# A change to a kernel

A Trainium2 kernel in raw Bass. Each change is traced through the code before it is run; then its result is given, and at the end why.

## The inputs

From the reference program:

~~~python
kernel_name = 'mk_adaln_ffn_d4_seqx_r4_18e123'
~~~

The reference program's inputs, by name, type and shape:

~~~text
x: float32 [8, 512, 256]
cond_1024: float32 [8, 256]
L0_cond_Wz: float32 [512, 256]
L0_cond_bz: float32 [256]
L0_cond_Wr: float32 [512, 256]
L0_cond_br: float32 [256]
L0_cond_Wh: float32 [512, 256]
L0_cond_bh: float32 [256]
L0_cond_Wp: float32 [256, 256]
L0_cond_bp: float32 [256]
L0_ffn_gate_w: float32 [256, 8]
L0_ffn_gate_b: float32 [8]
L0_ffn_w1: float32 [8, 256, 1024]
L0_ffn_b1: float32 [8, 1024]
L0_ffn_w2: float32 [8, 1024, 256]
L0_ffn_b2: float32 [8, 256]
L1_cond_router_W: float32 [512, 8]
L1_cond_router_bias: float32 [8]
L1_cond_w1: float32 [256, 512]
L1_cond_w3: float32 [256, 512]
L1_cond_w2: float32 [512, 256]
L1_cond_W1e: float32 [8, 256, 256]
L1_cond_W2e: float32 [8, 256, 256]
L1_ffn_w1: float32 [8, 256, 128]
L1_ffn_b1: float32 [8, 128]
L1_ffn_w2: float32 [8, 128, 256]
L1_ffn_b2: float32 [8, 256]
L1_ffn_centroids: float32 [8, 256]
L1_ffn_w_route: float32 [8, 256]
L2_cond_conv_b: float32 [256]
L2_cond_Wp: float32 [256, 128]
L2_cond_bp: float32 [128]
L2_cond_Ws: float32 [256, 64]
L2_cond_bs: float32 [64]
L2_cond_A_log: float32 [64]
L2_cond_dt_log: float32 [64]
L2_cond_Wo: float32 [64, 256]
L2_cond_bo: float32 [256]
L2_ffn_wf: float32 [256, 256]
L2_ffn_uf: float32 [256, 256]
L2_ffn_bf: float32 [256]
L2_ffn_wi: float32 [256, 256]
L2_ffn_ui: float32 [256, 256]
L2_ffn_bi: float32 [256]
L2_ffn_wc: float32 [256, 256]
L2_ffn_uc: float32 [256, 256]
L2_ffn_bc: float32 [256]
L2_ffn_wo: float32 [256, 256]
L2_ffn_uo: float32 [256, 256]
L2_ffn_bo: float32 [256]
L2_ffn_in_c: float32 [256]
L3_cond_weight: float32 [256, 256]
L3_ffn_w_router: float32 [256]
L3_ffn_W1: float32 [256, 1024]
L3_ffn_b1: float32 [1024]
L3_ffn_W2: float32 [1024, 256]
L3_ffn_b2: float32 [256]
~~~

## The kernel

This version passes the check below. Parts that the changes do not touch are left out, as marked.

~~~python
from contextlib import ExitStack
import numpy as np
import concourse.bass as bass
from concourse import mybir
F32 = mybir.dt.float32
F16 = mybir.dt.float16
U32 = mybir.dt.uint32
ALU = mybir.AluOpType
ACT = mybir.ActivationFunctionType
AX_X = mybir.AxisListType.X
P = 128
B, T, D = 8, 512, 256
KD = D // P
NTOK = B * T
STEPS = 16
TURNS = T // STEPS
CHUNK = 4
HSCALE = 256.0
WSCALE = 256.0
GSCALE = HSCALE * WSCALE
E = 8
RING = 4
TILE = 512
NTILE = NTOK // TILE
NSUB = TILE // P
FAR = -3.0e38
F0 = 1024 // P
FS = 512 // P
FE = 256 // P
N1C = FS + E * FE
NBLK = NTOK // P
F3 = 1024 // P
ET = 256
NET = (2 * NTOK // ET + E - 1 + 1) // 2 * 2
SLOTS = NET * ET
GRING = 4
TOPK3 = T // 2
NS = 64
def build_program(nc, t, out, stop=None, dbg=None):
    ctx = ExitStack()
    with ctx:
        def sb(name, shape, dt=F32):
            return ctx.enter_context(nc.sbuf_tensor(name, shape, dt))
        def sem(name):
            return ctx.enter_context(nc.semaphore(name))
        XT = sb("XT", [P, KD, NTOK])
        HT = sb("HT", [P, KD, NTOK])
        WA = sb("WA", [P, 8192])
        WB = sb("WB", [P, 11264])
        GB = sb("GB", [P, 8192])
        ident = sb("ident", [P, P])
        ones = sb("ones", [P, P])
        condrow = sb("condrow", [B, D])
        condT = sb("condT", [P, KD, B])
        banks = [ctx.enter_context(nc.psum_tensor(f"bank{i}", [P, 512], F32)) for i in range(8)]
        xstage = GB[:, 0:2048].rearrange("p (n s d) -> p n s d", n=2, s=4)
        wx = WB[:, 0:1536].rearrange("p (g k m) -> p g k m", g=3, k=KD)
        wraw = WB[:, 1536:3584].rearrange("p (g k m) -> p g k m", g=4, k=KD)
        wpart = WB[:, 4096:6144].bitcast(F16).rearrange("p (g n k m) -> p g n k m", g=4, n=2, k=KD)
        gbias = sb("gbias", [1, 4, D])
# ... lines 61 to 66 left out
        ES = ET // P
# ... lines 68 to 81 left out
        xg = nc.dram_tensor("tile_rows", [SLOTS, D], F32, kind="Internal").ap()
        yg = nc.dram_tensor("expert_rows", [SLOTS, D], F32, kind="Internal").ap()
        RL = 17
# ... lines 85 to 92 left out
        def rt(i, n=E):
            o = i * NBLK * E
            return GB[:, o:o + NBLK * n].rearrange("p (b n) -> p b n", n=n)
# ... lines 96 to 100 left out
        NMAX = NTOK // ET
# ... lines 102 to 147 left out
        before = GB[:, 0:1024].bitcast(F16).rearrange("p (s c) -> p s c", s=NSUB)
# ... lines 149 to 158 left out
        gdram = [nc.dram_tensor(f"gates{i}", [E, NTOK], F32, kind="Internal").ap() for i in range(3)]
# ... lines 160 to 163 left out
        hpart = sb("hpart", [P, 2, KD * B], F16)
        rhpart = sb("rhpart", [P, 2, KD * B], F16)
        rfull = sb("rfull", [P, KD * B])
        gate_r = sb("gate_r", [P, KD * B])
        gate_z = sb("gate_z", [P, KD * B])
        cand = sb("cand", [P, KD * B])
# ... lines 170 to 183 left out
        r_psum, z_psum, c_psum, p_psum = (sem(f"{n}_psum") for n in "rzcp")
        r_ready, z_ready, c_ready, p_ready = (sem(f"{n}_ready") for n in "rzcp")
        rh_part, rh_full = sem("rh_part"), sem("rh_full")
# ... lines 187 to 239 left out
        MOVED = 32 * NBLK // GRING
        LAG = 2
        STAGES = ["gru", "L0", "L1c", "L1", "L2c", "L2", "L3c", "L3"]
        def upto(stage):
            return stop is None or STAGES.index(stage) <= STAGES.index(stop)
        def cols(j, n=TILE):
            return bass.ds(j * TILE, n)
        def cols_of(b):
            return bass.ds(b * P, P)
        class Link:
            def __init__(self, eng, link_sem):
                self.eng, self.sem, self.n = eng, link_sem, 0
            def __call__(self, ins):
                ins.then_inc(self.sem, 1)
                self.n += 1
                self.eng.wait_ge(self.sem, self.n)
        NSPLIT = 4 * 3 + 4
        block = ctx.enter_context(nc.Block())
        @block.sync
        def _(sp):
# ... lines 260 to 262 left out
            sp.dma_start(condrow[:], t["cond_1024"]).then_inc(gru_b_loaded, 16)
            for g, n in enumerate(("Wr", "Wz", "Wh")):
                w = t["L0_cond_" + n].rearrange("(k p) m -> p k m", p=P)
                sp.dma_start(wx[:, g], w[:, 0:KD]).then_inc(gru_w_loaded, 16)
                sp.dma_start(wraw[:, g], w[:, KD:]).then_inc(gru_w_loaded, 16)
            sp.dma_start(wraw[:, 3], t["L0_cond_Wp"].rearrange("(k p) m -> p k m", p=P)).then_inc(gru_w_loaded, 16)
            for g, n in enumerate(("br", "bz", "bh", "bp")):
                sp.dma_start(gbias[0:1, g], t["L0_cond_" + n].rearrange("(a m) -> a m", a=1)).then_inc(gru_b_loaded, 16)
            with sp.Fori(1, B // 2) as j2:
                for i in range(2):
                    sp.wait_ge(x_stage_free, j2 * 2 + i - 1)
                    sp.dma_start(xstage[:, i], xrows[:, bass.ds(j2 * 2 + i, 1)]).then_inc(x_loaded[i], 16)
            def column(dst, src):
                return sp.dma_start(dst, src, allow_slow_non_contiguous=True)
            def load_expert(i, e):
                one = bass.ds(e, 1)
                sp.dma_start(w0_up[i], t["L0_ffn_w1"].rearrange("e (k p) f -> p e k f", p=P)[:, one]).then_inc(w0_loaded[i], 16)
                sp.dma_start(w0_down[i], t["L0_ffn_w2"].rearrange("e (f p) d -> p e f d", p=P)[:, one]).then_inc(w0_loaded[i], 16)
                column(b0_up[:, i], t["L0_ffn_b1"].rearrange("e (f p) -> p e f", p=P)[:, one]).then_inc(w0_loaded[i], 16)
                sp.dma_start(b0_row[:, i], t["L0_ffn_b2"][one].partition_broadcast(P)).then_inc(w0_loaded[i], 16)
# ... lines 283 to 291 left out
            sp.dma_start(v2b[:], t["L1_ffn_b2"]).then_inc(rw_loaded, 16)
            halves = lambda name: t[name].rearrange("(k p) -> p k", p=P)
            col = lambda name, a, n: t[name].rearrange("(p a) -> p a", a=1)[a:a + n]
            column(cb2[:], halves("L2_cond_conv_b")).then_inc(w2s_loaded, 16)
            column(bo2[:], halves("L2_cond_bo")).then_inc(w2s_loaded, 16)
            for i, (name, a) in enumerate((("L2_cond_A_log", 0), ("L2_cond_dt_log", 0), ("L2_cond_bp", 0),
                                           ("L2_cond_bp", NS), ("L2_cond_bs", 0))):
                column(small2[:, i:i + 1], col(name, a, NS)).then_inc(w2s_loaded, 16)
            for g, name in enumerate(("bf", "bi", "bc", "bo")):
                column(gb2[:, g], halves("L2_ffn_" + name)).then_inc(w2s_loaded, 16)
            column(cinit[:], halves("L2_ffn_in_c")).then_inc(w2s_loaded, 16)
# ... lines 303 to 305 left out
            def finish(src, waits):
                for sm, v in waits:
                    sp.wait_ge(sm, v)
                sp.dma_start(dbg, src).then_inc(dbg_done, 16)
                sp.wait_ge(dbg_done, 16)
# ... lines 311 to 314 left out
            if stop == "gru":
                finish(HT[:], [(hist_copied, 2 * TURNS + 2)])
                return
            def load_tile(i, n, wait):
                if wait:
                    sp.wait_ge(xgT_psum, n - 1)
                sp.dma_start(xrow[:, i], xg.rearrange("(n s p) d -> p n s d", p=P, s=ES)[:, bass.ds(n, 1)]).then_inc(xrow_loaded[i], 16)
                if wait:
                    sp.wait_ge(ffn[0]["out_free"], n)
                load_expert(i, sp.value_load(etab[0:1, bass.ds(n, 1)], min_val=0, max_val=E - 1))
            sp.wait_ge(etab_ready, 1)
            for q in range(GRING):
                sp.wait_ge(moved[q], MOVED)
            for i in range(2):
                load_tile(i, i, False)
            with sp.Fori(1, NET // 2) as n2:
                for i in range(2):
                    load_tile(i, n2 * 2 + i, True)
            sp.wait_ge(ffn[0]["out_free"], NET + 1)
            for dst, name in ((wsh1, "w1"), (wsh3, "w3"), (wsh2, "w2")):
# ... lines 335 to 337 left out
            def store_gates(l):
                sp.wait_ge(gT_ready, 2 * l)
                rows = gdram[l].rearrange("e (g q c) -> q e g c", q=NSUB, c=P)
                for q in range(NSUB):
                    sp.dma_start(rows[q], gT[q * E:(q + 1) * E]).then_inc(gates_stored, 16)
                sp.wait_ge(gates_stored, 16 * NSUB * l)
            def load_gates(l, i, j):
                src = gdram[l][:, cols(j)]
                sp.dma_start(g1[:, i], src.partition_broadcast(P)).then_inc(g_loaded[i], 16)
                if l == 2:
                    sp.dma_start(g1T[:, i], src).then_inc(g_loaded[i], 16)
# ... lines 349 to 352 left out
            sp.dma_start(v2, t["L1_ffn_w2"].rearrange("e p d -> p e d")).then_inc(w1f_loaded, 16)
            for g, name in enumerate(("wf", "wi", "wc", "wo", "uf", "ui", "uc", "uo")):
                sp.dma_start(uraw[:, g], t["L2_ffn_" + name].rearrange("(k p) m -> p k m", p=P)).then_inc(uraw_loaded, 16)
            for l, f in ((1, 1), (2, 2)):
# ... lines 357 to 383 left out
            with sp.Fori(0, B) as j:
                sp.wait_ge(otok_ready, j * 2 + 6)
                sp.dma_start(orows[:, bass.ds(j, 1)], otok).then_inc(stored, 16)
            sp.wait_ge(stored, B * 16 + 32)
        @block.gpsimd
        def _(pool):
            nc.gpsimd.memset(ident[:], 0.0).then_inc(ident_zero, 1)
            nc.gpsimd.memset(ones[:], 1.0).then_inc(const_ready, 1)
            for e in range(E):
                nc.gpsimd.memset(prefer[:, e:e + 1], float(E - e)).then_inc(prefer_ready, 1)
# ... lines 394 to 407 left out
            hview = HT[:].rearrange("p k (b t) -> p t k b", b=B)
            with pool.Fori(0, TURNS) as it:
                for half in range(2):
                    n = STEPS // 2
                    pool.wait_ge(h_full, it * STEPS + (half + 1) * n)
                    nc.gpsimd.tensor_tensor(hview[:, bass.ds(it * STEPS + half * n, n)],
                                            hist[:, half * n:(half + 1) * n].rearrange("p s (k b) -> p s k b", k=KD),
                                            unscale[:], ALU.mult).then_inc(hist_copied, 1)
            if not upto("L0"):
                return
            pool.wait_ge(slots_ready, 2)
            pool.wait_ge(xg_zeroed, 16 * (SLOTS * D // P // 4096))
            for b in range(NBLK):
                q = b % GRING
                pool.wait_ge(row_ready, b + 1)
                for c in range(2):
                    nc.gpsimd.indirect_dma_start(xg, bass.IndirectOffsetOnAxis(ap=slots[:, c, b:b + 1], axis=0),
                                                 hrow[:, q], None).then_inc(moved[q], 16)
            yrows = yg.rearrange("(n s p) d -> p n s d", p=P, s=ES)
            with pool.Fori(0, NET // 2) as n2:
                for i in range(2):
                    pool.wait_ge(ffn[0]["out_free"], n2 * 2 + i + 2)
                    nc.gpsimd.dma_start(yrows[:, bass.ds(n2 * 2 + i, 1)], yrow[:, i]).then_inc(yrow_stored[i], 16)
            for i in range(2):
                pool.wait_ge(yrow_stored[i], 16 * (NET // 2))
            pool.sem_inc(crow_ready, GRING)
            for b in range(NBLK):
                q = b % GRING
                pool.wait_ge(crow_ready, b + 1)
                for c in range(2):
                    nc.gpsimd.indirect_dma_start(grow[:, q, c], None, yg,
                                                 bass.IndirectOffsetOnAxis(ap=slots[:, c, b:b + 1], axis=0)).then_inc(moved[q], 16)
            if upto("L2"):
                pool.sem_inc(o2_added, 4)
                with pool.Fori(0, NTILE // 2) as j2:
                    for i in range(2):
                        for m in range(KD):
                            n = j2 * 4 + i * 2 + m
                            pool.wait_ge(o2_tanh, n + 1)
                            x_t = XT[:, m, cols(j2 * 2 + i)]
                            nc.gpsimd.tensor_tensor(x_t, x_t, y2[:, i, m], ALU.add).then_inc(o2_added, 1)
            if upto("L3"):
                pool.wait_ge(o2_added, 2 * B + 4)
                nc.gpsimd.memset(before[:], 1.0).then_inc(before_ready, 1)
                nc.gpsimd.memset(o3[:, 1], 0.0).then_inc(before_ready, 1)
                pool.wait_ge(before_ready, 2)
                nc.gpsimd.affine_select(out=before, in_=before, compare_op=ALU.is_gt, fill=0.0, base=0,
                                        pattern=[[-P, NSUB], [1, TILE]], channel_multiplier=-1).then_inc(before_ready, 1)
        @block.scalar
        def _(act):
            act.sem_inc(xT_copied[1], 1)
            xv = XT[:]
            with act.Fori(0, B) as j:
                act.wait_ge(xT_psum[1], j + 1)
                nc.scalar.copy(xv[:, 1, bass.ds(j * T, T)], banks[5][:]).then_inc(xT_copied[1], 1)
            bank = {"r": banks[0], "z": banks[1], "c": banks[2]}
            def gate_in(b, s):
                return b[:, 0:2 * STEPS * B].rearrange("p (m c) -> p m c", m=KD)[:, :, s * B:(s + 1) * B]
            def flat(x):
                return x[:].rearrange("p (k b) -> p k b", k=KD)
            with act.Fori(0, TURNS) as it:
                for s in range(STEPS):
                    n = it * STEPS + s + 1
                    act.wait_ge(r_psum, n)
                    nc.scalar.activation(flat(gate_r), gate_in(bank["r"], s), ACT.Tanh, scale=0.5 / GSCALE).then_inc(r_ready, 1)
                    act.wait_ge(z_psum, n)
                    nc.scalar.activation(flat(gate_z), gate_in(bank["z"], s), ACT.Tanh, scale=0.5 / GSCALE).then_inc(z_ready, 1)
                    act.wait_ge(c_psum, n)
                    nc.scalar.activation(flat(cand), gate_in(bank["c"], s), ACT.Tanh, scale=1.0 / GSCALE).then_inc(c_ready, 1)
                    if (s + 1) % CHUNK == 0:
                        q = s // CHUNK
                        act.wait_ge(p_psum, it * (STEPS // CHUNK) + q + 1)
                        pin = banks[3][:, 0:KD * (STEPS // CHUNK) * B].rearrange("p (m c) -> p m c", m=KD)
                        nc.scalar.activation(flat(entry), pin[:, :, q * B:(q + 1) * B], ACT.Tanh, scale=1.0 / GSCALE).then_inc(p_ready, 1)
            if not upto("L0"):
                return
            link = Link(act, ac)
            def routing_copies(l, first, square=None):
                for g in range(NTILE):
                    act.wait_ge(logit_psum, first + g + 1)
                    if square and g + 4 < NTILE:
                        square(g + 4)
                    if g >= 2:
                        act.wait_ge(logit_turned, first + g - 1)
                    n = RL if l == 2 else E
                    dst, src = logitT[0:n, g % 2], banks[6 + g % 2][0:n]
                    if l == 0:
                        i = nc.scalar.activation(dst, src, ACT.Identity, bias=rbias0[:])
                    elif l == 1:
                        i = nc.scalar.activation(dst, src, ACT.Sigmoid, bias=rcol[:, g:g + 1])
                    else:
                        i = nc.scalar.activation(dst, src, ACT.Identity)
                    i.then_inc(logitT_ready, 1)
            def gates_copy(l):
                for h in range(2):
                    act.wait_ge(gT_psum, 2 * l + h - 1)
                    nc.scalar.copy(gT[:, h * 4:h * 4 + 4], banks[6 + h][0:NSUB * E].rearrange("p (g c) -> p g c", c=P)
                                   ).then_inc(gT_ready, 1)
            def hidden(S, n, count, func, bias, done):
                act.wait_ge(S["up_psum"], count + 1)
                act.wait_ge(S["hid_used"], count + 1)
                nc.scalar.activation(hid[:, n], banks[n][:], func, bias=bias).then_inc(S[done], 1)
            act.wait_ge(rw_loaded, 9 * 16)
            routing_copies(0, 0)
            act.wait_ge(exp_in, 1)
            nc.scalar.activation(r_y, r_x, ACT.Exp).then_inc(exp_done, 1)
            act.wait_ge(xg_zeroed, 16 * (SLOTS * D // P // 4096))
            for b in range(NBLK):
                q = b % GRING
                act.wait_ge(row_psum, b + 1)
                if b >= GRING:
                    act.wait_ge(moved[q], 32 * (b // GRING))
                nc.scalar.copy(hrow[:, q], banks[q][:, 0:D]).then_inc(row_ready, 1)
            act.sem_inc(ffn[0]["hid_ready"], RING)
            S = ffn[0]
            with act.Fori(0, NET // 2) as n2:
                for i in range(2):
                    act.wait_ge(w0_loaded[i], n2 * 64 + 64)
                    for f in range(F0):
                        count = (n2 * 2 + i) * F0 + f
# ... lines 528 to 540 left out
            with act.Fori(0, NTILE) as j:
                for f in range(FS):
                    act.wait_ge(ffn[1]["up_psum"], j * NU1 + 2 * f + 1)
                    act.wait_ge(ffn[1]["hid_used"], j * N1C + f + 1)
                    nc.scalar.activation(hid[:, f % RING], banks[2 * f % RING][:], ACT.Tanh, scale=0.5).then_inc(ffn[1]["act_hid"], 1)
                for f in range(FS, N1C):
                    act.wait_ge(ffn[1]["up_psum"], j * NU1 + FS + f + 1)
# ... lines 548 to 553 left out
            def square(g):
                for k in range(KD):
                    i = nc.scalar.activation(sqt[:, g % 4, k], HT[:, k, g * TILE:(g + 1) * TILE], ACT.Square)
                i.then_inc(sq_ready, 1)
# ... lines 558 to 572 left out
            link(nc.scalar.activation(small2[:, 5:7], small2[:, 0:2], ACT.Abs))
            link(nc.scalar.activation(small2[:, 5:7], small2[:, 5:7], ACT.Exp, scale=-1.0))
            nc.scalar.activation(small2[:, 5:7], small2[:, 5:7], ACT.Ln, bias=1.0).then_inc(param_log, 1)
            act.sem_inc(ssm_taken[1], 1)
            with act.Fori(0, B) as j:
                act.wait_ge(p2_psum, j * 3 + 2 + 6)
                nc.scalar.activation(ssm_c[:, cols(j)], banks[1][0:NS], ACT.Tanh, bias=small2[:, 3:4]).then_inc(ssm_taken[1], 1)
            act.wait_ge(ssm_taken[0], B + 1)
            link(nc.scalar.activation(ssm[:], ssm_b[:], ACT.Abs))
            link(nc.scalar.activation(ssm[:], ssm[:], ACT.Exp, scale=-1.0))
            nc.scalar.activation(ssm[:], ssm[:], ACT.Ln, bias=1.0).then_inc(softplus_log, 1)
            for j in range(B):
# ... lines 585 to 593 left out
            with act.Fori(0, B) as j:
                for h in range(2):
                    for g in range(3):
                        act.wait_ge(gate2_psum, j * 6 + h * 3 + g + 1)
                        for m in range(KD):
                            i = nc.scalar.activation(lstm[:, h, g, m], banks[h * 3 + g][:, m * 256:(m + 1) * 256], ACT.Tanh,
                                                     scale=0.5 if g < 2 else 1.0, bias=gb2[:, g, m:m + 1])
                        i.then_inc(gate2_ready, 1)
            for m in range(KD):
                act.wait_ge(cpart_psum, m + 1)
                nc.scalar.activation(cpart[:, m], banks[6 + m][:], ACT.Identity, bias=gb2[:, 3, m:m + 1]).then_inc(cpart_ready, 1)
            with act.Fori(0, B // 2) as j2:
                for i in range(2):
                    for m in range(KD):
                        act.wait_ge(o2_sum, j2 * 4 + i * 2 + m + 1 + 4)
                        nc.scalar.activation(y2[:, i, m], y2[:, i, m], ACT.Tanh).then_inc(o2_tanh, 1)
            if not upto("L3c"):
                return
# ... lines 612 to 615 left out
            with act.Fori(0, B) as j:
                for m in range(KD):
                    act.wait_ge(c3_psum, j * 2 + m + 1 + 4)
                    nc.scalar.activation(HT[:, m, cols(j)], banks[m][:], ACT.Identity, scale=d3[:, m, bass.ds(j, 1)]).then_inc(c3_ready, 1)
            if not upto("L3"):
                return
            S = ffn[3]
            act.sem_inc(S["hid_ready"], RING)
            act.sem_inc(otok_ready, 2)
            with act.Fori(0, B) as j:
# ... lines 626 to 628 left out
                act.wait_ge(s3_row, j + 1)
                nc.scalar.activation(th3, srow, ACT.Tanh, scale=0.5).then_inc(s3_th, 1)
                for f in range(F3):
                    hidden(S, f % RING, j * F3 + f, ACT.Gelu_apprx_tanh, b3_up[:, f:f + 1], "hid_ready")
# ... lines 633 to 643 left out
        def _(dve):
            dve.sem_inc(xT_copied[0], 1)
            with dve.Fori(0, B) as j:
                dve.wait_ge(xT_psum[0], j + 1)
                nc.vector.tensor_copy(XT[:, 0, bass.ds(j * T, T)], banks[4][:]).then_inc(xT_copied[0], 1)
            dve.wait_ge(gru_w_loaded, 7 * 16)
            done = 0
# ... lines 651 to 659 left out
            for g in range(3):
                nc.vector.tensor_scalar(wx[:, g], wx[:, g], GSCALE, None, ALU.mult).then_inc(wsplit, 1)
            dve.wait_ge(gru_b_loaded, 5 * 16)
            nc.vector.tensor_scalar(gbias[:], gbias[:], GSCALE, None, ALU.mult).then_inc(wsplit, 1)
            dve.wait_ge(condT_psum, 1)
            nc.vector.tensor_copy(condT[:].rearrange("p k b -> p (k b)"), banks[6][:, 0:KD * B]).then_inc(condT_ready, 1)
            nc.vector.tensor_copy(entry[:], banks[6][:, 0:KD * B]).then_inc(p_ready, 1)
            def split_entry(n):
                dve.wait_ge(p_ready, n)
                nc.vector.tensor_scalar(hpart[:, 0], entry[:], HSCALE, None, ALU.mult).then_inc(e_part, 1)
                nc.vector.tensor_scalar(entry_s[:], entry[:], HSCALE, None, ALU.mult).then_inc(e_full, 1)
                dve.wait_ge(e_full, n)
                nc.vector.tensor_tensor(hpart[:, 1], entry_s[:], hpart[:, 0], ALU.subtract).then_inc(e_part, 1)
            NP = STEPS // CHUNK
            split_entry(1)
            with dve.Fori(0, TURNS) as it:
                for s in range(STEPS):
                    n = it * STEPS + s
                    h = entry_s[:] if s % CHUNK == 0 else hist[:, s - 1]
                    dve.wait_ge(r_ready, n + 1)
                    nc.vector.scalar_tensor_tensor(rhpart[:, 0], gate_r[:], 1.0, h, ALU.add, ALU.mult).then_inc(rh_part, 1)
                    nc.vector.scalar_tensor_tensor(rfull[:], gate_r[:], 1.0, h, ALU.add, ALU.mult).then_inc(rh_full, 1)
                    dve.wait_ge(rh_full, n + 1)
                    nc.vector.tensor_tensor(rhpart[:, 1], rfull[:], rhpart[:, 0], ALU.subtract).then_inc(rh_part, 1)
                    dve.wait_ge(z_ready, n + 1)
                    nc.vector.tensor_scalar(keep[:], gate_z[:], -0.5, 0.5, ALU.mult, ALU.add).then_inc(keep_ready, 1)
                    dve.wait_ge(keep_ready, n + 1)
                    nc.vector.tensor_tensor(keep_h[:], keep[:], h, ALU.mult).then_inc(keep_h_ready, 1)
                    if s % (STEPS // 2) == 0:
                        dve.wait_ge(hist_copied, it * 2 + 1 + s // (STEPS // 2))
                    dve.wait_ge(c_ready, n + 1)
                    nc.vector.scalar_tensor_tensor(upd[:], gate_z[:], 1.0, cand[:], ALU.add, ALU.mult).then_inc(upd_ready, 1)
                    dve.wait_ge(upd_ready, n + 1)
                    nc.vector.scalar_tensor_tensor(hpart[:, 0], upd[:], 0.5 * HSCALE, keep_h[:], ALU.mult, ALU.add).then_inc(h_part, 1)
                    nc.vector.scalar_tensor_tensor(hist[:, s], upd[:], 0.5 * HSCALE, keep_h[:], ALU.mult, ALU.add).then_inc(h_full, 1)
                    dve.wait_ge(h_full, n + 1)
                    nc.vector.tensor_tensor(hpart[:, 1], hist[:, s], hpart[:, 0], ALU.subtract).then_inc(h_part, 1)
                    if (s + 1) % CHUNK == 0:
                        split_entry(it * NP + (s // CHUNK + 2))
            if not upto("L0"):
                return
            link = Link(dve, vc)
            V = nc.vector
            wide = lambda x: x.to_broadcast([P, NBLK, E])
            pref = prefer[:].rearrange("p (a e) -> p a e", a=1).to_broadcast([P, NBLK, E])
            def top2(x):
                for m, p, mask in ((r_m1, r_p1, r_mask1), (r_m2, r_p2, r_mask2)):
                    link(V.tensor_reduce(m, x, AX_X, ALU.max))
                    link(V.tensor_tensor(r_eq, x, wide(m), ALU.is_equal))
                    link(V.tensor_tensor(r_tmp, r_eq, pref, ALU.mult))
                    link(V.tensor_reduce(p, r_tmp, AX_X, ALU.max))
                    link(V.tensor_tensor(mask, r_tmp, wide(p), ALU.is_equal))
                    if m is r_m1:
                        link(V.scalar_tensor_tensor(r_sel, mask, FAR, x, ALU.mult, ALU.add))
                        x = r_sel
            def take_logits(l, dst, n):
                dve.wait_ge(logit_turned, (l + 1) * NTILE)
                half = NBLK // 2
                for h, bank in ((0, banks[5]), (1, banks[4])):
                    link(V.tensor_copy(dst[:, h * half:(h + 1) * half], bank[:, 0:half * n].rearrange("p (b n) -> p b n", n=n)))
            dve.wait_ge(prefer_ready, E + 8)
            take_logits(0, r_log, E)
# ... lines 722 to 728 left out
            link(V.tensor_tensor(g_2, g_1, r_y, ALU.mult))
            by_expert = lambda x: x.rearrange("p (b e) -> p e b", e=E)
            by_block = lambda x: x.rearrange("p e b -> p b e")
            dve.wait_ge(prefix_psum, 1)
# ... lines 733 to 759 left out
            S = ffn[0]
            dve.sem_inc(S["out_free"], 1)
            dve.wait_ge(xgT_psum, 1)
            flat = lambda x: x.rearrange("p k c -> p (k c)")
            V.tensor_copy(flat(xgT[:, 0]), banks[6][:]).then_inc(xgT_ready, 1)
            def tile_rows(i, n, n2, first=False, last=False):
                if not last:
                    dve.wait_ge(xgT_psum, n + 2)
                    V.tensor_copy(flat(xgT[:, 1 - i]), banks[6][:]).then_inc(xgT_ready, 1)
                dve.wait_ge(w0_loaded[i], n2 * 64 + 64)
                if not first:
                    dve.wait_ge(yrow_stored[i], n2 * 16)
                dve.wait_ge(S["hid_used"], n * F0 + 2 * F0)
                for m in range(ES):
                    ins = V.tensor_tensor(yrow[:, i, m], banks[4 + m][:, 0:D], b0_row[:, i], ALU.add)
                ins.then_inc(S["out_free"], 1)
# ... lines 776 to 782 left out
            with dve.Fori(0, NBLK // GRING) as b4:
                for q in range(GRING):
                    b = b4 * GRING + q
                    dve.wait_ge(moved[q], MOVED + b4 * 32 + 32)
                    V.tensor_scalar(crow[:, q], grow[:, q, 0], gk[:, 0, bass.ds(b, 1)], None, ALU.mult).then_inc(weighted, 1)
                    dve.wait_ge(weighted, b + 1)
                    V.scalar_tensor_tensor(crow[:, q], grow[:, q, 1], gk[:, 1, bass.ds(b, 1)], crow[:, q], ALU.mult, ALU.add
# ... lines 790 to 825 left out
            S = ffn[1]
# ... lines 827 to 867 left out
            S = ffn[2]
# ... lines 869 to 971 left out
            for k in range(KD):
                V.tensor_scalar(wr3b[:, k], ones[:], wr3[:, k:k + 1], None, ALU.mult).then_inc(d3_in, 1)
            dve.wait_ge(d3_psum, 1)
            link(V.tensor_scalar(d3[:].rearrange("p k b -> p (k b)"), banks[6][:, 0:KD * B], 1e-8, None, ALU.add))
            V.reciprocal(d3[:], d3[:]).then_inc(d3_recip, 1)
            dve.wait_ge(o2_added, 2 * B + 4)
            with dve.Fori(0, B // 2) as j2:
                for i in range(2):
                    j = j2 * 2 + i
                    dve.wait_ge(c3_psum, j * 2 + 2)
                    for k in range(KD):
                        V.tensor_scalar(hid[:, 2 * i + k], XT[:, k, cols(j)], ys3[:, k, bass.ds(j, 1)], None, ALU.mult).then_inc(xs3_ready, 1)
            if not upto("L3"):
                return
            S = ffn[3]
# ... lines 987 to 999 left out
                    for s in range(NSUB):
                        V.tensor_scalar(beats[:, 0, s], srow, scol[:, s:s + 1], None, ALU.is_lt)
                        ins = V.scalar_tensor_tensor(beats[:, 1, s], srow, scol[:, s:s + 1], before[:, s], ALU.is_equal, ALU.mult)
                    ins.then_inc(beats_ready, 1)
                    dve.wait_ge(rank_psum, j + 1)
                    V.tensor_scalar(mask3, banks[7][:], float(TOPK3), None, ALU.is_lt).then_inc(mask_ready, 1)
                    dve.wait_ge(mask_ready, j + 1)
                    dve.wait_ge(s3_th, j + 1)
                    V.scalar_tensor_tensor(gate3, th3, 1.0, mask3, ALU.add, ALU.mult).then_inc(rank_taken, 1)
                    dve.wait_ge(rank_taken, j + 2)
                    dve.wait_ge(S["hid_used"], (j + 1) * F3 + RING)
                    dve.wait_ge(o3_psum, j * 2 + 2)
                    for m in range(KD):
                        ins = V.scalar_tensor_tensor(o3[:, i, m], banks[4 + m][:], b3_down[:, m:m + 1], gate3, ALU.add, ALU.mult)
                    ins.then_inc(S["out_free"], 1)
                    dve.wait_ge(S["out_free"], j + 2)
                    V.scalar_tensor_tensor(o3[:, i], o3[:, i], 0.5, XT[:, :, cols(j)], ALU.mult, ALU.add).then_inc(o3_part, 1)
                    dve.wait_ge(o3_part, j + 1)
                    V.tensor_tensor(o3[:, i], o3[:, i], HT[:, :, cols(j)], ALU.add).then_inc(o3_ready, 1)
        @block.tensor
        def _(pe):
            pe.wait_ge(const_ready, 2)
            with pe.Fori(0, B // 2) as j2:
                for i in range(2):
                    pe.wait_ge(x_loaded[i], j2 * 16 + 16)
                    for k in range(KD):
                        pe.wait_ge(xT_copied[k], j2 * 2 + i + 1)
                        for s in range(4):
                            last = nc.tensor.transpose(banks[4 + k][:, s * P:(s + 1) * P],
                                                       xstage[:, i, s, k * P:(k + 1) * P], ident[:])
                        last.then_inc(xT_psum[k], 1)
                    last = nc.tensor.transpose(banks[7][0:P, 0:P], ident[:], ident[:])
                    last.then_inc(x_stage_free, 1)
            pe.wait_ge(gru_b_loaded, 5 * 16)
            for k in range(KD):
                last = nc.tensor.transpose(banks[6][:, k * B:(k + 1) * B], condrow[:, k * P:(k + 1) * P], ident[0:B, 0:B])
            last.then_inc(condT_psum, 1)
            for k in range(KD):
                pe.wait_ge(xT_copied[k], B + 1)
            pe.wait_ge(gru_w_loaded, 7 * 16)
            pe.wait_ge(gru_b_loaded, 5 * 16)
            pe.wait_ge(wsplit, NSPLIT)
            xview = XT[:].rearrange("p k (b t) -> p k t b", b=B)
            NP = STEPS // CHUNK
            W = STEPS * B
            def project(bank, g, it):
                for m in range(KD):
                    o = bank[:, m * W:(m + 1) * W]
                    nc.tensor.matmul(o, gbias[0:1, g, m * P:(m + 1) * P], ones[0:1, 0:W], start=m == 0, stop=False,
                                     skip_group_check=True)
                    for k in range(KD):
                        nc.tensor.matmul(o, wx[:, g, k, m * P:(m + 1) * P], xview[:, k, bass.ds(it * STEPS, STEPS)],
                                         start=False, stop=False, skip_group_check=True)
            def recur(bank, g, width, s, part, wait):
                for a in range(2):
                    if wait:
                        wait(a)
                    for m in range(KD):
                        for k in range(KD):
                            for w in range(2 - a):
                                last = nc.tensor.matmul(bank[:, m * width + s * B:m * width + (s + 1) * B],
                                                        wpart[:, g, w, k, m * P:(m + 1) * P],
                                                        part[:, a, k * B:(k + 1) * B],
                                                        start=False, stop=True, skip_group_check=True)
                return last
            with pe.Fori(0, TURNS) as it:
                project(banks[0], 0, it)
                for s in range(STEPS):
                    n = it * STEPS + s
                    if s % CHUNK == 0:
                        wait = lambda a: pe.wait_ge(e_part, (it * NP + s // CHUNK) * 2 + a + 1)
                    else:
                        wait = lambda a: pe.wait_ge(h_part, (n - 1) * 2 + a + 1)
                    recur(banks[0], 0, W, s, hpart, wait).then_inc(r_psum, 1)
                    if s == 0:
                        project(banks[1], 1, it)
                    recur(banks[1], 1, W, s, hpart, None).then_inc(z_psum, 1)
                    if s == 0:
                        project(banks[2], 2, it)
                        for m in range(KD):
                            nc.tensor.matmul(banks[3][:, m * NP * B:(m + 1) * NP * B], gbias[0:1, 3, m * P:(m + 1) * P],
                                             ones[0:1, 0:NP * B], start=m == 0, stop=False, skip_group_check=True)
                    recur(banks[2], 2, W, s, rhpart, lambda a: pe.wait_ge(rh_part, n * 2 + a + 1)).then_inc(c_psum, 1)
                    if (s + 1) % CHUNK == 0:
                        recur(banks[3], 3, NP * B, s // CHUNK, hpart,
                              lambda a: pe.wait_ge(h_part, n * 2 + a + 1)).then_inc(p_psum, 1)
            if not upto("L0"):
                return
            pe.wait_ge(hist_copied, 2 * TURNS + 2)
            def logits(l, src, n, first, square=None):
                for g in range(NTILE + 1):
                    if g < NTILE:
                        if g >= 2:
                            pe.wait_ge(logitT_ready, first + g - 1)
                        o = banks[6 + g % 2][0:n]
                        for k in range(KD):
                            last = nc.tensor.matmul(o, rw[:, l, k, 0:n], src[:, k, g * TILE:(g + 1) * TILE],
                                                    start=k == 0, stop=k == KD - 1 and square is None)
                        if square is not None:
                            pe.wait_ge(sq_ready, g + 1)
                            for k in range(KD):
                                last = nc.tensor.matmul(o, rsq[:, k], square[:, g % 4, k], start=False, stop=k == KD - 1)
                        last.then_inc(logit_psum, 1)
                    if g >= 1:
                        h = g - 1
                        pe.wait_ge(logitT_ready, first + h + 1)
                        for q in range(NSUB):
                            b = h * NSUB + q
                            half = NBLK // 2
                            o = (banks[5], banks[4])[b // half][:, b % half * n:(b % half + 1) * n]
                            last = nc.tensor.transpose(o, logitT[0:n, h % 2, q * P:(q + 1) * P], ident[0:n, 0:n])
                        last.then_inc(logit_turned, 1)
            def turn_gates(l):
                pe.wait_ge(gates_ready, l)
                flat_w = r_w.rearrange("p b e -> p (b e)")
                for g in range(NTILE):
                    w = NSUB * E
                    last = nc.tensor.transpose(banks[6 + g // 4][0:w, g % 4 * P:(g % 4 + 1) * P], flat_w[:, g * w:(g + 1) * w], ident[:])
                    if g % 4 == 3:
                        last.then_inc(gT_psum, 1)
            def ffn_tile(S, n, src, up, down, j, out_extra=None):
                c0 = j * n
                for f in range(n + LAG):
                    if f < n:
                        pe.wait_ge(S["hid_ready"], c0 + f + 1)
                        for k in range(KD):
                            last = nc.tensor.matmul(banks[f % RING][:], up(f, k), src(k), start=k == 0, stop=k == KD - 1)
                        last.then_inc(S["up_psum"], 1)
                    h = f - LAG
                    if h == 0:
                        pe.wait_ge(S["out_free"], j + 1)
                        if out_extra:
                            out_extra()
                    if h >= 0:
                        pe.wait_ge(S["hid_ready"], c0 + h + 1 + RING)
# ... lines 1135 to 1137 left out
                        last.then_inc(S["hid_used"], 1)
            half_of = lambda m: slice(m * P, (m + 1) * P)
            pe.wait_ge(rw_loaded, 9 * 16)
            logits(0, HT, E, 0)
            pe.wait_ge(masks_ready, 1)
            flat_w = r_w.rearrange("p b e -> p (b e)")
            nc.tensor.matmul(banks[6][:, 0:NBLK * E], strict[:], flat_w, start=True, stop=True)
            nc.tensor.matmul(banks[7][:, 0:NBLK * E], ones[:], flat_w, start=True, stop=True).then_inc(prefix_psum, 1)
            for b in range(NBLK):
                if b >= GRING:
# ... lines 1148 to 1151 left out
            S = ffn[0]
            pe.sem_inc(S["hid_used"], F0)
            def turn_tile(i, n2):
                pe.wait_ge(xrow_loaded[i], n2 * 16 + 16)
                for k in range(KD):
                    for s in range(ES):
                        last = nc.tensor.transpose(banks[6][:, k * ET + s * P:k * ET + (s + 1) * P], xrow[:, i, s, half_of(k)], ident[:])
                last.then_inc(xgT_psum, 1)
# ... lines 1160 to 1182 left out
            with pe.Fori(0, NET // 2 - 1) as n2:
                for i in range(2):
                    expert_tile(i, n2 * 2 + i, False, n2)
            for i in range(2):
                expert_tile(i, NET - 2 + i, i == 1, NET // 2 - 1)
# ... lines 1188 to 1209 left out
            S = ffn[1]
            pe.sem_inc(S["hid_used"], RING)
            with pe.Fori(0, NTILE) as j:
                def chunk_of(u):
                    return u // 2 if u < 2 * FS else u - FS
# ... lines 1215 to 1227 left out
                def down_chunk(h):
                    if h == 0:
                        pe.wait_ge(S["out_free"], j + 1)
                    pe.wait_ge(S["hid_ready"], j * N1C + h + 1 + RING)
                    for m in range(KD):
                        if h < FS:
                            w = wsh2[:, h, half_of(m)]
                        else:
                            e, f = divmod(h - FS, FE)
                            w = w2e[:, e, f, half_of(m)]
                        last = nc.tensor.matmul(banks[4 + m][:], w, hid[:, h % RING], start=h == 0, stop=h == N1C - 1)
                    last.then_inc(S["hid_used"], 1)
# ... lines 1240 to 1254 left out
            S = ffn[2]
            pe.sem_inc(S["hid_used"], RING)
            with pe.Fori(0, NTILE // 2) as j2:
                for i in range(2):
                    j = j2 * 2 + i
                    def bias_sum():
                        pe.wait_ge(g_loaded[i], G2 + j2 * 32 + 32)
                        for m in range(KD):
                            nc.tensor.matmul(banks[4 + m][:], v2b[:, half_of(m)], g1T[:, i], start=True, stop=False)
                    ffn_tile(S, E, lambda k: HT[:, k, cols(j)], lambda f, k: v1[:, f, k], lambda h, m: v2[:, h, half_of(m)], j,
                             bias_sum)
            if not upto("L2c"):
# ... lines 1267 to 1270 left out
            with pe.Fori(0, B // 2) as j2:
                for i in range(2):
                    j = j2 * 2 + i
                    pe.wait_ge(conv_ready, j + 1)
                    for x, w in enumerate((wp2[:, :, 0:NS], wp2[:, :, NS:2 * NS], ws2)):
                        pe.wait_ge(ssm_taken[x], j + 1)
                        for k in range(KD):
# ... lines 1278 to 1280 left out
            for j in range(B):
                pe.wait_ge(ssm_y, j + 1)
                for m in range(KD):
                    n = j * KD + m
                    if n >= 4:
                        pe.wait_ge(z_ready2, n - 3)
                    nc.tensor.matmul(banks[n % 4][:], wo2[:, half_of(m)], ssm_b[:, j * TILE:(j + 1) * TILE], start=True, stop=True
                                     ).then_inc(y_psum, 1)
            if not upto("L2"):
# ... lines 1290 to 1301 left out
            with pe.Fori(0, B) as j:
                for h in range(2):
                    n = j * 2 + h
                    for part in range(2):
                        if part:
                            pe.wait_ge(cell_ready, n + 1)
                        for g in range(3):
                            if not part:
                                pe.wait_ge(gate2_ready, n * 3 + g + 1)
                            for m in range(KD):
                                for k in range(KD):
                                    src = c2[:, k, h * 256:(h + 1) * 256] if part else HT[:, k, bass.ds(j * TILE + h * 256, 256)]
                                    last = nc.tensor.matmul(banks[h * 3 + g][:, m * 256:(m + 1) * 256],
                                                            uT[:, g + 4 * part, k, half_of(m)], src,
                                                            start=not part and m == 0 and k == 0, stop=part == 1, skip_group_check=True)
                            if part:
                                last.then_inc(gate2_psum, 1)
# ... lines 1319 to 1352 left out
            S = ffn[3]
# ... lines 1354 to 1357 left out
            def turn_out(h, n, slot):
                for s in (2 * h, 2 * h + 1):
                    for m in range(KD):
                        last = nc.tensor.transpose(banks[6][:, (s % 2) * D + m * P:(s % 2) * D + (m + 1) * P],
                                                   o3[:, slot, m, s * P:(s + 1) * P], ident[:])
                last.then_inc(o3_psum, 1)
# ... lines 1364 to 1388 left out
_OUT_SHAPE = (B, T, D)
def kernel(**inputs):
    from concourse import bacc as _bacc
    from concourse.bass_utils import run_bass_kernel_spmd as _run
    nc = _bacc.Bacc("TRN2", target_bir_lowering=False, num_devices=1)
    arrays, t = {}, {}
    for name, a in inputs.items():
        a = np.ascontiguousarray(a)
        arrays[f"in_{name}"] = a
        t[name] = nc.dram_tensor(f"in_{name}", a.shape, mybir.dt.from_np(a.dtype), kind="ExternalInput").ap()
    out = nc.dram_tensor("out_0", _OUT_SHAPE, F32, kind="ExternalOutput").ap()
    build_program(nc, t, out)
    return _run(nc, [arrays], core_ids=[0]).results[0]["out_0"]
~~~

## The check

Each version is built for the chip and then run in the instruction-level simulator with its race detector on. The run must end, and the outputs must be finite and agree with the reference within bounds. A version can fail by a data race, a semaphore race, a deadlock, NaN or inf, wrong values, a read of memory that it has not written, or a refusal by the build. The simulator fills memory that was never written with NaN and refuses most reads of bytes that still belong to an earlier tile.

## Change 1, to the kernel above

~~~diff
--- before.py
+++ after.py
@@ -460,25 +460,27 @@
             with act.Fori(0, B) as j:
                 act.wait_ge(xT_psum[1], j + 1)
                 nc.scalar.copy(xv[:, 1, bass.ds(j * T, T)], banks[5][:]).then_inc(xT_copied[1], 1)
-            bank = {"r": banks[0], "z": banks[1], "c": banks[2]}
             def gate_in(b, s):
                 return b[:, 0:2 * STEPS * B].rearrange("p (m c) -> p m c", m=KD)[:, :, s * B:(s + 1) * B]
             def flat(x):
                 return x[:].rearrange("p (k b) -> p k b", k=KD)
-            with act.Fori(0, TURNS) as it:
+            def gru_turn(it, r_bank, z_bank, c_bank, p_bank):
                 for s in range(STEPS):
                     n = it * STEPS + s + 1
                     act.wait_ge(r_psum, n)
-                    nc.scalar.activation(flat(gate_r), gate_in(bank["r"], s), ACT.Tanh, scale=0.5 / GSCALE).then_inc(r_ready, 1)
+                    nc.scalar.activation(flat(gate_r), gate_in(r_bank, s), ACT.Tanh, scale=0.5 / GSCALE).then_inc(r_ready, 1)
                     act.wait_ge(z_psum, n)
-                    nc.scalar.activation(flat(gate_z), gate_in(bank["z"], s), ACT.Tanh, scale=0.5 / GSCALE).then_inc(z_ready, 1)
+                    nc.scalar.activation(flat(gate_z), gate_in(z_bank, s), ACT.Tanh, scale=0.5 / GSCALE).then_inc(z_ready, 1)
                     act.wait_ge(c_psum, n)
-                    nc.scalar.activation(flat(cand), gate_in(bank["c"], s), ACT.Tanh, scale=1.0 / GSCALE).then_inc(c_ready, 1)
+                    nc.scalar.activation(flat(cand), gate_in(c_bank, s), ACT.Tanh, scale=1.0 / GSCALE).then_inc(c_ready, 1)
                     if (s + 1) % CHUNK == 0:
                         q = s // CHUNK
                         act.wait_ge(p_psum, it * (STEPS // CHUNK) + q + 1)
-                        pin = banks[3][:, 0:KD * (STEPS // CHUNK) * B].rearrange("p (m c) -> p m c", m=KD)
+                        pin = p_bank[:, 0:KD * (STEPS // CHUNK) * B].rearrange("p (m c) -> p m c", m=KD)
                         nc.scalar.activation(flat(entry), pin[:, :, q * B:(q + 1) * B], ACT.Tanh, scale=1.0 / GSCALE).then_inc(p_ready, 1)
+            with act.Fori(0, TURNS // 2) as it2:
+                for turn in range(2):
+                    gru_turn(it2 * 2 + turn, *banks[turn * 4:turn * 4 + 4])
             if not upto("L0"):
                 return
             link = Link(act, ac)
@@ -1042,14 +1044,21 @@
             xview = XT[:].rearrange("p k (b t) -> p k t b", b=B)
             NP = STEPS // CHUNK
             W = STEPS * B
-            def project(bank, g, it):
+            def projections(it, r_bank, z_bank, c_bank, p_bank):
+                for g, bank in enumerate((r_bank, z_bank, c_bank)):
+                    for m in range(KD):
+                        o = bank[:, m * W:(m + 1) * W]
+                        nc.tensor.matmul(o, gbias[0:1, g, m * P:(m + 1) * P], ones[0:1, 0:W], start=m == 0, stop=False,
+                                         skip_group_check=True)
+                        yield
+                        for k in range(KD):
+                            nc.tensor.matmul(o, wx[:, g, k, m * P:(m + 1) * P], xview[:, k, bass.ds(it * STEPS, STEPS)],
+                                             start=False, stop=False, skip_group_check=True)
+                            yield
                 for m in range(KD):
-                    o = bank[:, m * W:(m + 1) * W]
-                    nc.tensor.matmul(o, gbias[0:1, g, m * P:(m + 1) * P], ones[0:1, 0:W], start=m == 0, stop=False,
-                                     skip_group_check=True)
-                    for k in range(KD):
-                        nc.tensor.matmul(o, wx[:, g, k, m * P:(m + 1) * P], xview[:, k, bass.ds(it * STEPS, STEPS)],
-                                         start=False, stop=False, skip_group_check=True)
+                    nc.tensor.matmul(p_bank[:, m * NP * B:(m + 1) * NP * B], gbias[0:1, 3, m * P:(m + 1) * P],
+                                     ones[0:1, 0:NP * B], start=m == 0, stop=False, skip_group_check=True)
+                    yield
             def recur(bank, g, width, s, part, wait):
                 for a in range(2):
                     if wait:
@@ -1062,30 +1071,33 @@
                                                         part[:, a, k * B:(k + 1) * B],
                                                         start=False, stop=True, skip_group_check=True)
                 return last
-            with pe.Fori(0, TURNS) as it:
-                project(banks[0], 0, it)
+            def gru_turn(it, gates, next_gates):
+                following = projections((it + 1) & (TURNS - 1), *next_gates)
                 for s in range(STEPS):
                     n = it * STEPS + s
                     if s % CHUNK == 0:
                         wait = lambda a: pe.wait_ge(e_part, (it * NP + s // CHUNK) * 2 + a + 1)
                     else:
                         wait = lambda a: pe.wait_ge(h_part, (n - 1) * 2 + a + 1)
-                    recur(banks[0], 0, W, s, hpart, wait).then_inc(r_psum, 1)
-                    if s == 0:
-                        project(banks[1], 1, it)
-                    recur(banks[1], 1, W, s, hpart, None).then_inc(z_psum, 1)
-                    if s == 0:
-                        project(banks[2], 2, it)
-                        for m in range(KD):
-                            nc.tensor.matmul(banks[3][:, m * NP * B:(m + 1) * NP * B], gbias[0:1, 3, m * P:(m + 1) * P],
-                                             ones[0:1, 0:NP * B], start=m == 0, stop=False, skip_group_check=True)
-                    recur(banks[2], 2, W, s, rhpart, lambda a: pe.wait_ge(rh_part, n * 2 + a + 1)).then_inc(c_psum, 1)
+                    recur(gates[0], 0, W, s, hpart, wait).then_inc(r_psum, 1)
+                    recur(gates[1], 1, W, s, hpart, None).then_inc(z_psum, 1)
+                    recur(gates[2], 2, W, s, rhpart, lambda a: pe.wait_ge(rh_part, n * 2 + a + 1)).then_inc(c_psum, 1)
+                    next(following, None)
                     if (s + 1) % CHUNK == 0:
-                        recur(banks[3], 3, NP * B, s // CHUNK, hpart,
+                        recur(gates[3], 3, NP * B, s // CHUNK, hpart,
                               lambda a: pe.wait_ge(h_part, n * 2 + a + 1)).then_inc(p_psum, 1)
+                        next(following, None)
+                for _ in following:
+                    pass
+            for _ in projections(0, *banks[0:4]):
+                pass
+            with pe.Fori(0, TURNS // 2) as it2:
+                for turn in range(2):
+                    gru_turn(it2 * 2 + turn, banks[turn * 4:turn * 4 + 4], banks[4 - turn * 4:8 - turn * 4])
             if not upto("L0"):
                 return
             pe.wait_ge(hist_copied, 2 * TURNS + 2)
+            pe.wait_ge(p_ready, TURNS * NP + 1)
             def logits(l, src, n, first, square=None):
                 for g in range(NTILE + 1):
                     if g < NTILE:
~~~

### Trace

1. Hunks in order.
 - ACT: the `bank` dict goes. `gru_turn(it, r_bank, z_bank, c_bank, p_bank)` runs from a loop of `TURNS // 2` with two turns, on `banks[0:4]` and `banks[4:8]`.
 - PE: `project` becomes the generator `projections`, which covers r, z, c and the p bias with a `yield` after each matmul.
 - PE: `gru_turn` drives `following` for turn `(it + 1) & (TURNS - 1)` in the other four banks. Turn 0 is projected before the loop.
 - PE: a new `pe.wait_ge(p_ready, TURNS * NP + 1)` follows the `hist_copied` wait.

2. Bank pairing. TURNS = 512/16 = 32. For turn 0 of a pair PE uses `banks[0:4]` with next `banks[4:8]`; for turn 1 it uses `banks[4:8]` with next `banks[0:4]`. ACT slices `banks[turn * 4:turn * 4 + 4]`, so both engines agree: turn 0 on 0–3, turn 1 on 4–7, turn 30 on 0–3, turn 31 on 4–7. DVE reads no gate bank, so its loop of 32 need not change. The value `n = it * STEPS + s` still covers 0 to 511 on all sides.

3. Generator count. Three gates times two m times (1 bias + 2 k) gives 18 yields, plus 2 for p, which makes 20. Calls to `next` number 16 for the steps plus 4 at chunk ends, also 20. The twentieth call issues the last p bias, and `for _ in following` only finishes the generator. Every projection for turn it+1 is issued before that turn's first `recur`.

4. Accumulation bits. Is a partial sum cleared by a start in the same bank? For each bank `start=m == 0` appears once per turn, as the first matmul into it. The Trainium skill's PSUM page states that such a start clears bits over the whole bank for the written quadrants, and that a later matmul overwrites where the bit is clear. So the m=1 bias at columns 128–255 overwrites, its two k matmuls add, and all `recur` calls add. The interleaved `recur` calls go to the other four banks, whose bits are not touched by this start. TensorE matmuls complete in program order, so bias, projection and recurrence land in that order.

5. First trip, banks 4 and 5. They held the input transposes, read by DVE and ACT. The loop `pe.wait_ge(xT_copied[k], B + 1)` precedes the GRU, and each semaphore receives 1 + 8 = 9 increments, so all copies are finished before `banks[4]` is written at s=0.

6. First trip, bank 6. DVE copies it into `condT` and `entry`, neither covered by `wsplit`. Can PE overwrite it early? The thirteenth `next` falls at s=10. Before that PE passes `e_part` at s=0, which comes from `split_entry(1)` after `p_ready` >= 1, and that increment sits on the `entry` copy itself. The `condT` copy is earlier on DVE's strict FIFO, and `h_part` and `e_part` waits at s=1 to 9 add many later DVE completions. Closed. Bank 7 saw only PE's own transposes of `ident`.

7. Write after read in a middle trip, turn 1 (it=1). `next` first writes bank 0, which ACT read through turn 0. The call comes after `recur(gates[2], ...)`, which waits `rh_part` >= 33 and 34. DVE makes those after `r_ready` >= 17, the r activation of turn 1 step 0. On ACT this follows turn 0's r, z, c and p reads at s=15. Also, `e_part` at s=0 needs `p_ready` >= 5, the p activation of turn 0's q=3. Thus every ACT read of banks 0–3 is complete before PE writes there. The reverse parity is the same with 4–7.

8. Collisions within a turn. While ACT reads z, c or p of the current four banks, PE's added matmuls go to the other four. PE returns to the current r bank only after `h_part` or `e_part`, both behind `c_ready`, so r, z and c of that step are already read. The p bank is written again a chunk later, behind `e_part`, hence behind `p_ready`.

9. SBUF operands. PE still consumes `hpart` before `c_psum` or `p_psum` is raised, and DVE rewrites it only after `c_ready` or `p_ready`. DVE rewrites `rhpart` after the next `r_ready`, whose `r_psum` stands after the c matmuls in PE order. The projection reads `XT`, `wx`, `gbias` and `ones`, all settled by the waits before the loop, and nothing printed rewrites them during the GRU.

10. Last trip, it=31. `(32) & 31` is 0, so the slice is tokens 0–15, inside T=512. The results land in banks 0–3 and are not consumed. Their last ACT reads were in turn 30, ordered as in step 7. Those groups never get `stop=True`. The PSUM page gives `last_mm` no effect on the chip, and the matmuls carry `skip_group_check=True`. Later PE work in these banks is later in PE order, and printed matmuls there begin with a start.

11. Leaving the loop. Turn 31 uses banks 4–7, and `logits` writes 6 and 7, then 5 and 4. ACT's final r, z and c reads precede the last `h_full`, hence `hist_copied` at 66. The final p read from bank 7 is not behind `h_full`. The new wait covers it: `p_ready` totals 1 from DVE + 32*4 from ACT = 129 = `TURNS * NP + 1`. It needs every increment, so no other mix can satisfy it, and it can be reached: PE has already raised `p_psum` 128 times. No cycle arises.

12. Builder. `&` on a loop expression is not used in other printed lines. The language has register expressions, and the Trainium skill does not say whether this operator keeps a bound. The ACT operands are PSUM reads at the same columns as before, only in other banks. The name `bank` is not used elsewhere in the printed ACT code.

13. Weighing. The riskiest new access is `logits` writing bank 7 after ACT's last p read, closed by `pe.wait_ge(p_ready, TURNS * NP + 1)`; next is bank 6 against the `entry` copy, closed by `e_part`. The residual doubt is the `&` expression and the groups left open in banks 0–3. The forecast is a pass.

Verdict before the run: it passes the check (chance of passing: 87 in 100).

### Result

The version passed the check.

## Why change 1 passed

A near version failed with a data race:

~~~text
PsumBankConflict: PSUM bank conflict (core 0): PE WRITE(bank7) and the earlier Activation READ(bank7) both use PSUM bank 7, partitions 0-31, and nothing orders them: the earlier instruction is Activation instruction #1672 and engine PE is only synchronized with Activation instructions through #1671.
Prior Instruction I-1293 : ACT Activation wait:S[p_psum]>=R[Activation_tmp_1290] out=[dt.float32@entry_set:[[16, 128], [1, 16]]] in=[dt.float32@bank7_set+24:[[512, 128], [32, 2], [1, 8]], 0, 0.0000152587890625, 0] func=ActivationFunctionType.Tanh  update:S[p_ready]++1
[cut]
~~~

From that version to this one:

~~~diff
--- before.py
+++ after.py
@@ -1098,4 +1098,5 @@
                 return
             pe.wait_ge(hist_copied, 2 * TURNS + 2)
+            pe.wait_ge(p_ready, TURNS * NP + 1)
             def logits(l, src, n, first, square=None):
                 for g in range(NTILE + 1):
~~~

The weakest place is the exit from the recurrence. Turn 31 now runs on `banks[4:8]`, so the last read for `entry`, `pin` at q=3, is in bank 7. After the loop `logits` writes banks 6 and 7, and its g=1 matmul has no wait of its own (`if g >= 2`).

`hist_copied` at 66 covers ACT's r, z and c reads, because `h_full` needs `c_ready`. The p activation comes after them on ACT and nothing in that chain waits for it. `pe.wait_ge(p_ready, TURNS * NP + 1)` does: 1 DVE increment plus 32·4 from ACT make 129, so every one is needed.

The near version lacks only that line. Its message names ACT's Tanh from `bank7_set+24`, updating `p_ready`, with PE synchronized only through the instruction before it. The PE write is cut off; likely it is the g=1 logits matmul.

The deciding rule is the PSUM page's: two engines on one bank and quadrant must be ordered, whatever the columns. Before the change the p reads were in `banks[3]`, which `logits` does not write. Inside the loop `rh_part` and `e_part` order each reuse of the other four banks.

On a chip. No chip run of this version is shown, and a pass in the simulator leaves that open.

The trace in hindsight. The forecast was right. Step 11 decided it: the last p read "is not behind `h_full`", and 1 + 32*4 = 129 covers it; the near version's message shows that hazard. The recounts agree: 20 yields against 20 `next` calls, the thirteenth at s=10, `rh_part` 33 and 34, `p_ready` 5. Step 12 left open whether `&` works on a loop expression; the pass settles that the build takes it and that the values agree. Step 10's groups left open in banks 0–3 also draw no error in the simulator. Where steps 9 and 10 say "printed", the left-out lines were not checked.

To carry over. When a loop is changed to alternate between PSUM bank sets, find the last reader in the final turn's set and check that the next code's first write to those banks is ordered behind that reader, by a wait on its own semaphore or on a chain that includes it, not on a chain that ends before it.
